# Pacing the indirect row gathers on the gpsimd queue in both layers

A Trainium2 kernel in raw Bass, reviewed for correctness before it was run.

## The reference

~~~python
import numpy as np
import jax
import jax.numpy as jnp
def _softmax(x, axis=-1):
    return jax.nn.softmax(x, axis=axis)
def _gelu(x):
    return jax.nn.gelu(x, approximate=True)
def _silu(x):
    return jax.nn.silu(x)
def _sigmoid(x):
    return jax.nn.sigmoid(x)
def _layernorm(x, axis=-1, eps=1e-05):
    m = jnp.mean(x, axis=axis, keepdims=True)
    v = jnp.var(x, axis=axis, keepdims=True)
    return (x - m) / jnp.sqrt(v + eps)
def _scatter_add(tgt, idx, src, axis=0):
    return tgt.at[idx].add(src)
def _segment_sum(src, seg, n):
    return jax.ops.segment_sum(src, seg, n)
kernel_name = 'mk_gnn_preln_d2_gnn_r8_390278'
def setup_inputs(seed: int=0):
    np.random.seed(seed)
    _w = jnp.asarray
    def _rec_inputs():
        import jax
        import jax.numpy as jnp
        _gk = jax.random.key(seed)
        x = -8.776e-05 + 1 * jax.random.normal(jax.random.fold_in(_gk, 1), (12500, 64), jnp.float32)
        src = jax.random.randint(jax.random.fold_in(_gk, 2), (400000,), 0, 12500, jnp.int32)
        dst = jax.random.randint(jax.random.fold_in(_gk, 3), (400000,), 0, 12500, jnp.int32)
        _o = jnp.argsort(dst, stable=True)
        src = src[_o]
        dst = dst[_o]
        edge_attr_32 = 0.000167468 + 1.0002 * jax.random.normal(jax.random.fold_in(_gk, 11), (400000, 32), jnp.float32)
        return (x, src, dst, edge_attr_32)
    x, src, dst, edge_attr_32 = _rec_inputs()
    def _L0_gnn_setup():
        import jax, jax.numpy as jnp
        import numpy as np
        EPS = 1e-05
        def _layernorm(x, g, b):
            mu = jnp.mean(x, axis=-1, keepdims=True)
            var = jnp.mean((x - mu) ** 2, axis=-1, keepdims=True)
            return (x - mu) * jax.lax.rsqrt(var + EPS) * g + b
        N, E, IN, ED, OUT = (10000, 160000, 64, 32, 64)
        key = jax.random.key(seed)
        ks = jax.random.split(key, 12)
        def lin(k, fan_in, shape):
            bound = 1.0 / np.sqrt(fan_in)
            return jax.random.uniform(k, shape, jnp.float32, -bound, bound)
        return {'node_features': jax.random.normal(ks[0], (N, IN), jnp.float32), 'edge_index': jax.random.randint(ks[1], (2, E), 0, N, jnp.int64), 'edge_features': jax.random.normal(ks[2], (E, ED), jnp.float32), 'W1': lin(ks[3], IN + ED, (IN + ED, OUT)), 'b1': lin(ks[4], IN + ED, (OUT,)), 'g1': jnp.ones((OUT,), jnp.float32), 'be1': jnp.zeros((OUT,), jnp.float32), 'W2': lin(ks[5], OUT, (OUT, OUT)), 'b2': lin(ks[6], OUT, (OUT,)), 'Wu': lin(ks[7], OUT + IN, (OUT + IN, OUT)), 'bu': lin(ks[8], OUT + IN, (OUT,)), 'gn': jnp.ones((OUT,), jnp.float32), 'bn': jnp.zeros((OUT,), jnp.float32)}
    _L0_gnn_all = _L0_gnn_setup()
    _L0_gnn_in = {k: v for k, v in _L0_gnn_all.items() if k in ('W1', 'b1', 'g1', 'be1', 'W2', 'b2', 'Wu', 'bu', 'gn', 'bn')}
    del _L0_gnn_all
    def _L1_gnn_setup():
        import jax, jax.numpy as jnp
        import numpy as np
        EPS = 0.0
        key = jax.random.key(seed)
        ks = jax.random.split(key, 5)
        N, E, D_IN, D_H, D_OUT = (6250, 100000, 64, 256, 64)
        x = jax.random.normal(ks[0], (N, D_IN), dtype=jnp.float32)
        edge_index = jax.random.randint(ks[1], (2, E), 0, N, dtype=jnp.int64)
        W1 = jax.random.normal(ks[2], (D_IN, D_H), dtype=jnp.float32) * (1.0 / np.sqrt(D_IN))
        b1 = jnp.zeros((D_H,), dtype=jnp.float32)
        W2 = jax.random.normal(ks[3], (D_H, D_OUT), dtype=jnp.float32) * (1.0 / np.sqrt(D_H))
        b2 = jnp.zeros((D_OUT,), dtype=jnp.float32)
        return {'x': x, 'edge_index': edge_index, 'W1': W1, 'b1': b1, 'W2': W2, 'b2': b2}
    _L1_gnn_all = _L1_gnn_setup()
    _L1_gnn_in = {k: v for k, v in _L1_gnn_all.items() if k in ('W1', 'b1', 'W2', 'b2')}
    del _L1_gnn_all
    return {'x': x, 'src': src, 'dst': dst, 'edge_attr_32': edge_attr_32, 'L0_gnn_W1': _L0_gnn_in['W1'], 'L0_gnn_b1': _L0_gnn_in['b1'], 'L0_gnn_g1': _L0_gnn_in['g1'], 'L0_gnn_be1': _L0_gnn_in['be1'], 'L0_gnn_W2': _L0_gnn_in['W2'], 'L0_gnn_b2': _L0_gnn_in['b2'], 'L0_gnn_Wu': _L0_gnn_in['Wu'], 'L0_gnn_bu': _L0_gnn_in['bu'], 'L0_gnn_gn': _L0_gnn_in['gn'], 'L0_gnn_bn': _L0_gnn_in['bn'], 'L1_gnn_W1': _L1_gnn_in['W1'], 'L1_gnn_b1': _L1_gnn_in['b1'], 'L1_gnn_W2': _L1_gnn_in['W2'], 'L1_gnn_b2': _L1_gnn_in['b2']}
def reference(x, src, dst, edge_attr_32, L0_gnn_W1, L0_gnn_b1, L0_gnn_g1, L0_gnn_be1, L0_gnn_W2, L0_gnn_b2, L0_gnn_Wu, L0_gnn_bu, L0_gnn_gn, L0_gnn_bn, L1_gnn_W1, L1_gnn_b1, L1_gnn_W2, L1_gnn_b2):
    import jax
    import jax.numpy as jnp
    def _L0_gnn_ref(node_features, edge_index, edge_features, W1, b1, g1, be1, W2, b2, Wu, bu, gn, bn):
        import jax, jax.numpy as jnp
        import numpy as np
        EPS = 1e-05
        def _layernorm(x, g, b):
            mu = jnp.mean(x, axis=-1, keepdims=True)
            var = jnp.mean((x - mu) ** 2, axis=-1, keepdims=True)
            return (x - mu) * jax.lax.rsqrt(var + EPS) * g + b
        src_idx, tgt_idx = (edge_index[0], edge_index[1])
        N = node_features.shape[0]
        src_feats = node_features[src_idx]
        h = jnp.concatenate([src_feats, edge_features], axis=-1)
        h = jax.nn.silu(_layernorm(h @ W1 + b1, g1, be1))
        messages = jax.nn.silu(h @ W2 + b2)
        agg = jax.ops.segment_sum(messages, tgt_idx, num_segments=N)
        combined = jnp.concatenate([agg, node_features], axis=-1)
        updated = jax.nn.silu(combined @ Wu + bu)
        return _layernorm(updated, gn, bn)
    def _L1_gnn_ref(x, edge_index, W1, b1, W2, b2):
        import jax, jax.numpy as jnp
        import numpy as np
        EPS = 0.0
        src, dst = (edge_index[0], edge_index[1])
        msgs = x[src]
        agg = jax.ops.segment_sum(msgs, dst, num_segments=x.shape[0])
        h = (1.0 + EPS) * x + agg
        h = jnp.maximum(h @ W1 + b1, 0.0)
        return h @ W2 + b2
    edge_index = jnp.stack([src, dst])
    h = jnp.maximum(_layernorm(x, axis=-1), 0.0)
    x = x + _L0_gnn_ref(h, edge_index, edge_attr_32, L0_gnn_W1, L0_gnn_b1, L0_gnn_g1, L0_gnn_be1, L0_gnn_W2, L0_gnn_b2, L0_gnn_Wu, L0_gnn_bu, L0_gnn_gn, L0_gnn_bn)
    h = jnp.maximum(_layernorm(x, axis=-1), 0.0)
    x = x + _L1_gnn_ref(h, edge_index, L1_gnn_W1, L1_gnn_b1, L1_gnn_W2, L1_gnn_b2)
    return x
_drawn_inputs = setup_inputs
def setup_inputs(seed=0):
    import zlib
    import numpy as np
    out = dict(_drawn_inputs(seed))
    spreads = {'L0_gnn_g1': (1.0, 0.2),
     'L0_gnn_be1': (0.0, 0.1),
     'L0_gnn_gn': (1.0, 0.2),
     'L0_gnn_bn': (0.0, 0.1),
     'L1_gnn_b1': (0.0, 0.8),
     'L1_gnn_b2': (0.0, 0.8)}
    factors = {'L0_gnn_bu': 2.668}
    for name, (base, spread) in spreads.items():
        noise = np.random.default_rng([zlib.crc32(name.encode()), seed]).standard_normal(out[name].shape)
        drawn = base * np.exp(spread * noise) if base else spread * noise
        out[name] = jnp.asarray(drawn.astype(out[name].dtype))
    for name, factor in factors.items():
        out[name] = (out[name] * factor).astype(out[name].dtype)
    return out
~~~

## The kernel before

This version passed the check below.

Parts that the change does not touch are left out, as marked.

~~~python
import concourse.bass as bass
from concourse import mybir
from contextlib import ExitStack
def build_gnn(nc, x, src, dst, src_dense, dst_dense, edge_pairs, edge_last, W1, b1, g1, be1, W2, b2, Wu, bu, gn, bn, M1, c1, M2, c2, out):
    f32, bf16, f16, i32 = mybir.dt.float32, mybir.dt.bfloat16, mybir.dt.float16, mybir.dt.int32
    ALU = mybir.AluOpType
    ACT = mybir.ActivationFunctionType
    X = mybir.AxisListType.X
    XY = mybir.AxisListType.XY
    EPS = 1e-5
    N, F = x.shape
    ED = edge_last.shape[1]
    BLOCKS, BC = src.shape[1], src.shape[2]
    EB = 128 * BC
    UN = 5
    ROUNDS = BLOCKS // UN
    WIN = 64
    WINDOWS = -(-N // WIN)
    H = M1.shape[1]
    HS = H // 128
    TP = max(t for t in range(1, 129) if N % t == 0)
    T = N // TP
    Q = 4
    CH = 20 if T % 20 == 0 else Q
    CHUNKS = T // CH
    BQ = CH // Q
    PAIRS = -(-BC // 2)
    DENSE, GC = src_dense.shape[1], src_dense.shape[2]
    GP = -(-GC // 2)
    PW = 12
    GW = 128
    BANKS = -(-BLOCKS // 512)
    PER = 512 // GP
    GBANKS = -(-DENSE // PER)
    G0 = ROUNDS - DENSE
    assert GC == UN * BC and G0 == DENSE + 1 and 4 * T <= 512 and PW == 12 and DENSE % 2 == 0
    assert BC % 2 == 1 and BLOCKS % UN == 0 and T % CH == 0 and CH % Q == 0 and F == 64 and ED == 32 and TP * Q <= 512
    ctx = ExitStack()
    with ctx:
        def sb(name, shape, dt=f32):
            return ctx.enter_context(nc.sbuf_tensor(name, shape, dt))
# ... lines 42 to 61 left out
        def sem(name):
            return ctx.enter_context(nc.semaphore(name))
        ptab = nc.dram_tensor("layer0_rows", (N, F), f32, kind="Internal").ap()
        htab = nc.dram_tensor("layer1_rows", (N, F), f32, kind="Internal").ap()
        xtab = nc.dram_tensor("residual_rows", (N, F), f32, kind="Internal").ap()
# ... lines 67 to 106 left out
        OHS = 4
        XB = T * F * 4
# ... lines 109 to 125 left out
        HB = 3
# ... lines 127 to 154 left out
        ps = ctx.enter_context(nc.psum_tensor("ps", [128, 8, 512], f32))
        zp, tp, mp, ag = ([ps[:, 2 * k + i, :] for i in range(2)] for k in range(4))
        x_t = x.rearrange("(t p) f -> p t f", p=TP)
        out_t = out.rearrange("(t p) f -> p t f", p=TP)
        ptab_t = ptab.rearrange("(t p) f -> p t f", p=TP)
        xtab_t = xtab.rearrange("(t p) f -> p t f", p=TP)
        htab_t = htab.rearrange("(t p) f -> p t f", p=TP)
        def bcast(a, n):
            return a.unsqueeze(2).broadcast_to([a.shape[0], a.shape[1], n])
        def per_tile(a, n):
            return a.unsqueeze(1).broadcast_to([a.shape[0], n, a.shape[1]])
        NORM = 15
        def wait(eng, semaphore, value):
            if not isinstance(value, int) or value > 0:
                eng.wait_ge(semaphore, value)
        def repeated(eng, count, body, lead=1):
# ... lines 171 to 175 left out
        def wait_alone(eng, name):
            if name not in turns:
                turns[name] = sem(f"turns_of_{name}")
            eng.sem_inc(turns[name], 1)
        HALF = 6
        RSTD = 12
        def rstd_step(v, k, total, y, t):
            if k == 0:
                return v.tensor_scalar(total, total, 1.0 / F, EPS, ALU.mult, ALU.add)
            if k == 1:
                return v.tensor_scalar(t.bitcast(i32), total.bitcast(i32), 1, None, ALU.logical_shift_right)
            if k == 2:
                return v.tensor_scalar(y.bitcast(i32), t.bitcast(i32), -1.0, float(0x5F3759DF), ALU.mult, ALU.add)
# ... lines 189 to 224 left out
        WL = 16 * 20
        with nc.Block() as block:
# ... lines 227 to 282 left out
            def _(v):
# ... lines 284 to 289 left out
                v.wait_ge(s_iota, 4)
                v.tensor_scalar(ident[:, :], iot[:, :], 0.0, None, ALU.is_equal).then_inc(s_const, 1)
                v.tensor_copy(winf[:, :, :], wint[:, :, :]).then_inc(s_const, 1)
                v.tensor_copy(keyf[:, :], key_i[:, 0:PW * T]).then_inc(s_const, 1)
                v.tensor_copy(lowf[:, :], key_i[:, 0:TP]).then_inc(s_const, 1)
                def chunk(g):
# ... lines 296 to 299 left out
                    wait(v, s_norm, NORM * g + 1)
                    v.tensor_scalar(stat[:, 1, :], stat[:, 0, :], 1.0 / F, None, ALU.mult).then_inc(s_norm, 1)
                    wait(v, s_norm, NORM * g + 2)
                    wait(v, s_pad, g)
# ... lines 304 to 312 left out
                for k, (lo, w) in enumerate(((F, w1n[F:2 * F, :]), (0, w1e[0:ED, 0:F]), (ED, w1e[ED:2 * ED, F:2 * F]),
# ... lines 314 to 316 left out
                    v.wait_ge(s_dstep, 3 * k + 1)
                    v.tensor_scalar(m, m, 1.0 / F, None, ALU.mult).then_inc(s_dstep, 1)
                    v.wait_ge(s_dstep, 3 * k + 2)
                    v.tensor_scalar(w, w, m, None, ALU.subtract).then_inc(s_dstep, 1)
                v.tensor_copy(b2part[:, 0, :], rows[:, 0, :]).then_inc(s_b2, 1)
                for k in range(2):
# ... lines 323 to 385 left out
                v.memset(keys_all[:, DENSE, :], 0.0).then_inc(s_fin, 1)
                v.tensor_scalar(at_int[:, :, :], offs[0:1, :, :], float(T), None, ALU.mult).then_inc(s_dstep, 1)
                v.tensor_copy(number[:, :], number_i[:, :]).then_inc(s_dstep, 1)
                v.wait_ge(s_dstep, nb + 20)
# ... lines 390 to 392 left out
                v.wait_ge(s_dstep, nb + 21)
                v.tensor_scalar(held_all[:, :], held_all[:, :], 0.0, None, ALU.is_gt).then_inc(s_dstep, 1)
                v.tensor_reduce(worst_row[:, :], ag[0][0:1, 0:128], X, ALU.max).then_inc(s_dstep, 1)
                v.wait_ge(s_dstep, nb + 23)
                v.tensor_scalar(flag[:, :], worst_row[:, :], 0.0, None, ALU.is_gt).then_inc(s_dstep, 1)
                v.wait_ge(s_bp, BANKS + 1)
                v.tensor_copy(gb[:, :, :], ag[1][:, 0:3 * F].rearrange("p (k f) -> p k f", k=3)).then_inc(s_dstep, 1)
            @block.scalar
            def _(a):
# ... lines 402 to 411 left out
                    wait(a, s_pr, BQ * g + max(q - 1, 0))
                    a.activation(cols[:, q % 2, :], tp[q % 2][:, 0:Q * TP], ACT.Copy).then_inc(s_cp, 1)
                def table_rows(g, q):
                    wait(a, s_pr, BQ * g + q + 1)
                    wait(a, s_ps[q], 16 * g)
                    a.activation(prow[:, q * Q:(q + 1) * Q, :],
                                 mp[q % 2][0:TP, 0:Q * F].rearrange("p (t f) -> p t f", t=Q),
                                 ACT.Copy).then_inc(s_prc, 1)
                def step(g):
                    last = g - 1
                    for q in range(BQ):
                        if q == min(2, BQ - 1) and not (isinstance(g, int) and g == CHUNKS):
                            square(g)
                        if not isinstance(g, int) or g > 0:
                            columns(last, q)
                            if q:
                                table_rows(last, q - 1)
                    if not isinstance(g, int) or g > 0:
                        table_rows(last, BQ - 1)
                    if not (isinstance(g, int) and g == CHUNKS):
                        relu(g)
                a.wait_ge(s_const, 10)
                repeated(a, CHUNKS, step, 2)
                step(CHUNKS)
            @block.tensor
            def _(pe):
                pe.wait_ge(s_const, 10)
                pe.wait_ge(s_dstep, 12)
                pe.wait_ge(s_b1, 1)
                def turn(g, q):
                    wait(pe, s_cp, BQ * g + max(q - 1, 0))
                    wait_alone(pe, "tensor")
                    for t in range(Q):
                        mm = pe.transpose(tp[q % 2][:, t * TP:(t + 1) * TP], hpad[:, q * Q + t, :],
                                          ident[0:TP, 0:TP])
                    mm.then_inc(s_tr, 1)
                def chunk(g):
                    wait(pe, s_pad, g + 1)
                    turn(g, 0)
                    for q in range(BQ):
                        if q < BQ - 1:
                            turn(g, q + 1)
                        wait(pe, s_cp, BQ * g + q + 1)
                        wait(pe, s_prc, BQ * g + max(q - 1, 0))
                        pe.matmul(mp[q % 2][0:TP, 0:Q * F], ones[:, 0:TP], b1q[:, :, :].rearrange("o t f -> o (t f)"),
                                  start=True, stop=False)
                        for t in range(Q):
                            mm = pe.matmul(mp[q % 2][0:TP, t * F:(t + 1) * F], cols[F:2 * F, q % 2, t * TP:(t + 1) * TP],
                                           w1n[F:2 * F, :], start=False, stop=(t == Q - 1))
                        mm.then_inc(s_pr, 1)
                repeated(pe, CHUNKS - 1, chunk)
                pe.wait_ge(s_dstep, 15)
                for k in range(BANKS):
                    lo, n = 512 * k, min(512, BLOCKS - 512 * k)
                    pe.matmul(ag[k][:, 0:n], ones[:, :], base_row[:, lo:lo + n], start=True, stop=True).then_inc(s_bp, 1)
                for k in range(GBANKS):
                    lo, hi = k * PER, min((k + 1) * PER, DENSE)
                    pe.matmul(zp[k][:, 0:(hi - lo) * GP], ones[:, :],
                              pair_row[:, lo:hi, :].rearrange("o s q -> o (s q)"), start=True, stop=True).then_inc(s_g, 1)
                chunk(CHUNKS - 1)
                pe.wait_ge(s_dstep, 15 + BANKS)
                pe.matmul(ag[1][:, 0:3 * F], ones[:, :], rows[:, 2:5, :].rearrange("o k f -> o (k f)"),
                          start=True, stop=True).then_inc(s_bp, 1)
                pe.wait_ge(s_dstep, 16 + BANKS + 3 * GBANKS + 14)
                pe.transpose(ag[0][0:1, 0:128], worst[:, 6:7], ident[:, :]).then_inc(s_wt, 1)
        def gather(pool, table, n, j, done):
            for c in range(BC):
                pool.indirect_dma_start(
                    out=gat[:, j, c, :], out_offset=None, in_=table[:, :],
                    in_offset=bass.IndirectOffsetOnAxis(ap=idx[:, j, c:c + 1], axis=0)).then_inc(done, 16)
        def edge_products(pe, j):
            for k in range(PAIRS):
                two = 2 * k + 1 < BC
                mm = pe.matmul(zp[j % 2][:, 2 * k * F:(2 * k + 1 + two) * F],
                               ea[0:(1 + two) * ED, j, k * 128:(k + 1) * 128],
                               w1e[0:(1 + two) * ED, 0:(1 + two) * F], start=True, stop=True)
            return mm
        def transposes(pe, j):
            for k in range(PAIRS):
                mm = pe.transpose(tp[j % 2][:, k * 128:(k + 1) * 128],
                                  zn[:, j % 2, 2 * k:2 * k + 2, :].rearrange("p c f -> p (c f)"), ident[:, :])
            return mm
        def second_products(pe, j):
            o = mp[j % 2]
            pe.matmul(o[:, 0:BC * F], ones_b[:, :], b2rep[:, :, :].rearrange("o c f -> o (c f)"),
                      start=True, stop=False, skip_group_check=True)
            for k in range(BC // 2):
                mm = pe.matmul(o[:, k * 128:(k + 1) * 128], hT[:, j, k * 128:(k + 1) * 128], w2d[:, :],
                               start=False, stop=(k == PAIRS - 1), skip_group_check=True)
            if BC % 2:
                k = BC // 2
                mm = pe.matmul(o[:, k * 128:k * 128 + F], hT[0:F, j, k * 128:(k + 1) * 128],
                               w2d[0:F, 0:F], start=False, stop=True, skip_group_check=True)
            return mm
        def window_sums(pe, j, rows_of, to=ag):
            for c in range(BC):
                mm = pe.matmul(to[j % 2][0:F, 0:WIN], rows_of[:, c, :], oh[:, j, c, :],
                               start=(c == 0), stop=(c == BC - 1))
            return mm
        def one_hot(v, j, rel):
            return v.tensor_tensor(oh[:, j, :, :], winf[:, :, :], bcast(rel, WIN), ALU.is_equal)
        def block_of(t, n):
            return t[:, n, :] if isinstance(n, int) else t[:, bass.ds(n, 1), :].rearrange("p o c -> p (o c)")
        def load_edges(sp, n, j, done):
            def of(t):
                return t[n, :, :] if isinstance(n, int) else t[bass.ds(n, 1), :, :].rearrange("o k e -> (o k) e")
            sp.dma_start(ea[:, j, 0:(BC // 2) * 128], of(edge_pairs)).then_inc(done, 16)
            sp.dma_start(ea[0:ED, j, (BC // 2) * 128:], of(edge_last)).then_inc(done, 16)
        def indices(a, n, j):
            return a.activation(idx[:, j, :], block_of(src_all, n), ACT.Copy)
        def add_sums(v, n, j, of=ag):
            b = v.value_load(base_int[0:1, bass.ds(n, 1)], min_val=0, max_val=N)
            to = cT[0:F, bass.ds(b, WIN)]
            return v.tensor_tensor(to, to, of[j % 2][0:F, 0:WIN], ALU.add)
        def before(j):
            return 1 if j == 0 else 2
        def lagged(r, j, lag):
            r2, j2 = r + (j - lag) // UN, (j - lag) % UN
            return r2, j2, r2 * UN + j2
        def there(n):
            return not isinstance(n, int) or 0 <= n < BLOCKS
        def rounds(eng, step, lag, lead=1):
            for j in range(lead * UN):
                step(j // UN, j % UN)
            with eng.Fori(lead, ROUNDS - 1) as r:
                for j in range(UN):
                    step(r, j)
            for j in range(UN + lag):
                step(ROUNDS - 1, j)
        def flagged(eng):
            return eng.value_load(flag[0:1, 0:1], min_val=0, max_val=1)
        g_idx = sem("l0_index_ready")
        g_ea = [sem(f"l0_edges_loaded{j}") for j in range(UN)]
        g_gat = [sem(f"l0_rows_gathered{j}") for j in range(UN)]
        g_ep = sem("l0_edge_products")
        g_z = sem("l0_z_ready")
        g_sq = sem("l0_z_squared")
        g_red = sem("l0_squares_summed")
        g_ra = sem("l0_rstd_first_steps")
        g_rb = sem("l0_rstd_last_steps")
        g_n = sem("l0_z_normalised")
        g_t = sem("l0_z_transposed")
        g_h = sem("l0_hidden_ready")
        g_m = sem("l0_second_products")
        g_msg = sem("l0_messages_ready")
        g_oh = sem("l0_one_hot_ready")
        g_sum = sem("l0_window_summed")
        g_add = sem("l0_sums_added")
        with nc.Block() as block:
            @block.sync
            def _(sp):
                def step(r, j):
                    n = r * UN + j
                    wait(sp, g_ep, n - UN + 1)
                    load_edges(sp, n, j, g_ea[j])
                with sp.If(flagged(sp) == 0):
                    rounds(sp, step, 0)
            @block.gpsimd
            def _(pool):
                def step(r, j):
                    n = r * UN + j
                    wait(pool, g_idx, n + 1)
                    wait(pool, g_z, n - UN + 1)
                    wait_alone(pool, "gpsimd")
                    gather(pool, ptab, n, j, g_gat[j])
                with pool.If(flagged(pool) == 0):
                    rounds(pool, step, 0)
            @block.tensor
            def _(pe):
                def step(r, j):
                    _, s, n = lagged(r, j, 3)
                    if there(n):
                        wait(pe, g_n, n + 1)
                        wait(pe, g_h, n + 1 - before(s))
                        transposes(pe, s).then_inc(g_t, 1)
                    _, s, n = lagged(r, j, 4)
                    if there(n):
                        wait(pe, g_h, n + 1)
                        wait(pe, g_msg, n + 1 - before(s))
                        second_products(pe, s).then_inc(g_m, 1)
                    q, s, n = lagged(r, j, -1)
                    if there(n):
                        wait(pe, g_ea[s], q * 32 + 32)
                        wait(pe, g_z, n + 1 - before(s))
                        edge_products(pe, s).then_inc(g_ep, 1)
                    _, s, n = lagged(r, j, 5)
                    if there(n):
                        wait(pe, g_msg, n + 1)
                        wait(pe, g_oh, n + 1)
                        wait(pe, g_add, n + 1 - before(s))
                        window_sums(pe, s, msg[:, s, :, :]).then_inc(g_sum, 1)
                pe.wait_ge(s_zero, 1)
                with pe.If(flagged(pe) == 0):
                    pe.wait_ge(g_ea[0], 32)
                    edge_products(pe, 0).then_inc(g_ep, 1)
                    rounds(pe, step, 5, lead=2)
            @block.scalar
            def _(a):
                def step(r, j):
                    _, s, n = lagged(r, j, 0)
                    if there(n):
                        wait(a, g_z, n + 1)
                        wait(a, g_red, n + 1 - before(s))
                        a.activation(sq[:, s % 2, :, :], zb[:, s, :, :], ACT.Square).then_inc(g_sq, 1)
                        if there(n + UN):
                            indices(a, n + UN, s).then_inc(g_idx, 1)
                    _, s, n = lagged(r, j, 3)
                    if there(n):
                        wait(a, g_t, n + 1)
                        wait(a, g_m, n + 1 - UN)
                        a.activation(hT[:, s, :], tp[s % 2][:, 0:PAIRS * 128], ACT.Silu,
                                     bias=gcol[:, 1:2], scale=gcol[:, 0:1]).then_inc(g_h, 1)
                    _, s, n = lagged(r, j, 4)
                    if there(n):
                        wait(a, g_m, n + 1)
                        wait(a, g_sum, n + 1 - UN)
                        a.activation(msg[:, s, :, :], mp[s % 2][:, 0:BC * F].rearrange("p (c f) -> p c f", c=BC),
                                     ACT.Silu).then_inc(g_msg, 1)
                with a.If(flagged(a) == 0):
                    for j in range(UN):
                        indices(a, j, j).then_inc(g_idx, 1)
                    rounds(a, step, 4, lead=2)
            @block.vector
            def _(v):
                def first_step(k, s, n):
                    if there(n):
                        wait(v, g_ra if k else g_red, n * HALF + k if k else n + 1)
                        rstd_step(v, k, st[:, s, 0, :], st[:, s, 1, :], st[:, s, 2, :]).then_inc(g_ra, 1)
                def last_step(k, s, n):
                    if there(n):
                        wait(v, g_rb if k else g_ra, n * HALF + (k if k else HALF))
                        rstd_step(v, HALF + k, st[:, s, 0, :], st[:, s, 1, :], st[:, s, 2, :]).then_inc(g_rb, 1)
                def step(r, j):
                    q, s, n = lagged(r, j, 0)
                    _, s1, n1 = lagged(r, j, 1)
                    _, s2, n2 = lagged(r, j, 2)
                    _, s3, n3 = lagged(r, j, 3)
                    _, s6, n6 = lagged(r, j, 6)
                    last_step(0, s2, n2)
                    first_step(0, s1, n1)
                    if there(n):
                        wait(v, g_ep, n + 1)
                        wait(v, g_gat[s], q * (16 * BC) + 16 * BC)
                        wait(v, g_n, n + 1 - UN)
                        v.tensor_tensor(zb[:, s, :, :], zp[s % 2][:, 0:BC * F].rearrange("p (c f) -> p c f", c=BC),
# ... lines 657 to 683 left out
                with v.If(flagged(v) == 0):
                    rounds(v, step, 6, lead=2)
        def general(layer, table):
            def gsem(name):
                return sem(f"general{layer}_{name}")
# ... lines 689 to 699 left out
            def gpsimd(pool):
                with pool.Fori(0, BLOCKS) as n:
                    pool.wait_ge(x_idx, n + 1)
                    wait_alone(pool, "gpsimd")
                    gather(pool, table, n, 0, x_gat)
            def scalar(a):
                with a.Fori(0, BLOCKS) as n:
# ... lines 707 to 736 left out
            def vector(v):
# ... lines 738 to 740 left out
                with v.Fori(0, BLOCKS) as n:
# ... lines 742 to 754 left out
                    with v.Fori(0, WINDOWS) as w:
                        k = n * WINDOWS + w
                        v.wait_ge(x_rel, k * 2 + n + 1)
                        v.tensor_scalar(reln[:, :], dst_n[:, :], wbase[:, :], None, ALU.subtract).then_inc(x_rel, 1)
                        v.wait_ge(x_rel, k * 2 + n + 2)
                        v.wait_ge(x_sum, k + 1)
                        one_hot(v, 0, reln[:, :]).then_inc(x_oh, 1)
                        v.tensor_scalar(wbase[:, :], wbase[:, :], float(WIN), None, ALU.add).then_inc(x_rel, 1)
                        v.wait_ge(x_sum, k + 2)
                        v.wait_ge(x_add, k + 1)
# ... lines 765 to 769 left out
            with nc.Block() as block:
# ... lines 771 to 787 left out
                def _(v):
                    with v.If(flagged(v) != 0):
                        vector(v)
        general(0, ptab)
        u_w = sem("update_columns_ready")
        u_u = sem("update_products")
# ... lines 794 to 809 left out
        with nc.Block() as block:
            @block.gpsimd
            def _(pool):
# ... lines 813 to 817 left out
                def chunk(g):
                    for q in range(BQ):
                        wait(pool, u_u, BQ * g + max(q - 1, 0))
                        pool.tensor_copy(cols[:, q % 2, :],
                                         cT[:, bass.ds(g * (CH * TP) + q * Q * TP, Q * TP)]).then_inc(u_w, 1)
                    if not isinstance(g, int) or g > 1:
                        low_part(g - 2)
                repeated(pool, CHUNKS, chunk, 2)
# ... lines 826 to 828 left out
            def _(pe):
# ... lines 830 to 848 left out
                def step(g):
                    update(g)
                    if not isinstance(g, int) or g > 0:
                        turn_rows(g - 1)
                repeated(pe, CHUNKS, step, 2)
                turn_rows(CHUNKS - 1)
            @block.scalar
            def _(a):
# ... lines 857 to 881 left out
                def step(g):
                    if not isinstance(g, int) or g > 0:
                        square(g - 1, 0)
                    silu(g)
                    if not isinstance(g, int) or g > 1:
                        middle_part(g - 2)
                    if not isinstance(g, int) or g > 0:
                        square(g - 1, 1)
                        table_rows(g - 1)
# ... lines 891 to 897 left out
            def _(v):
                def mean_of(of, base):
                    v.tensor_reduce(stat[:, 0, :], of, X, ALU.add).then_inc(u_v, 1)
                    v.wait_ge(u_v, base + 1)
                    v.tensor_scalar(stat[:, 1, :], stat[:, 0, :], 1.0 / F, None, ALU.mult).then_inc(u_v, 1)
                    v.wait_ge(u_v, base + 2)
                def scale(base, g, k):
# ... lines 905 to 915 left out
                def chunk(g):
# ... lines 917 to 921 left out
                    v.tensor_tensor(xc[:, :, :], upd[:, :, :], bcast(stat[:, 1, :], F), ALU.subtract).then_inc(u_c, 1)
                    if not isinstance(g, int) or g > 0:
                        without_high(g - 1)
                    scale(first, g, 0)
                    wait(v, u_v, second)
                    v.tensor_tensor(xc[:, :, :], xc[:, :, :], per_tile(gb[0:TP, 0, :], CH), ALU.mult).then_inc(u_x, 1)
                    wait(v, u_x, 3 * g + 1)
                    v.tensor_tensor(xc[:, :, :], xc[:, :, :], per_tile(gb[0:TP, 1, :], CH), ALU.add).then_inc(u_x, 1)
                    wait(v, u_x, 3 * g + 2)
                    v.tensor_tensor(xg, xg, xc[:, :, :], ALU.add).then_inc(u_x, 1)
                    wait(v, u_x, 3 * g + 3)
                    wait_alone(v, "vector")
                    mean_of(xg, second)
                    v.tensor_tensor(xc[:, :, :], xg, bcast(stat[:, 1, :], F), ALU.subtract).then_inc(u_c, 1)
                    scale(second, g, 1)
                repeated(v, CHUNKS, chunk, 2)
                without_high(CHUNKS - 1)
            @block.sync
            def _(sp):
                def chunk(g):
                    wait(sp, u_x, 3 * g + 3)
                    sp.dma_start(xtab_t[:, bass.ds(g * CH, CH), :], xs[:, bass.ds(g * CH, CH), :]).then_inc(u_xst, 16)
                    wait(sp, u_h, g + 1)
                    sp.dma_start(htab_t[:, bass.ds(g * CH, CH), :], prow[:, :, :]).then_inc(u_st, 16)
                repeated(sp, CHUNKS, chunk)
                sp.wait_ge(u_st, 16 * CHUNKS)
                sp.wait_ge(u_xst, 16 * CHUNKS)
        k_idx = sem("l1_index_ready")
        k_gat = [sem(f"l1_rows_gathered{j}") for j in range(UN)]
        k_oh = sem("l1_one_hot_ready")
        k_sum = sem("l1_window_summed")
        k_add = sem("l1_sums_added")
        d_zero = sem("counts_zeroed")
        d_load = sem("group_keys_loaded")
        d_half = sem("column_keys_compared")
        d_key = sem("column_one_hots_ready")
        d_use = sem("columns_multiplied")
        d_first = sem("pair_first_node_added")
        d_copy = sem("pair_nodes_copied")
        d_sum = sem("group_summed")
        d_raw = sem("group_sums_copied")
        d_turn = sem("group_sums_turned")
        d_add = sem("group_sums_added")
        WT = PW // 3 * T
        built = [ps[:TP, 3 * k:3 * k + 3, 0:WT] for k in range(2)]
        wide = ps[:, 6, 0:3 * F]
        turned = ps[0:F, 7, 128:128 + GW]
        agl = [ps[:, 7, :]] * 2
        PARTS = 12
        def two(body):
            def both(e):
                body(2 * e, 0)
                body(2 * e + 1, 1)
            return both
        def columns_back(c):
            return OHS if c >= OHS else c + GC - max(k for k in range(GC) if k % OHS == c)
        def group_of(t, d):
            return t[:, d, :] if isinstance(d, int) else t[:, bass.ds(d, 1), :].rearrange("p o c -> p (o c)")
        with nc.Block() as block:
            @block.gpsimd
            def _(pool):
                def step(r, j):
                    n = r * UN + j
                    wait(pool, k_idx, n + 1)
                    wait(pool, k_sum, n - UN + 1)
                    wait_alone(pool, "gpsimd")
                    gather(pool, htab, n, j, k_gat[j])
                def both(r):
                    for j in range(UN):
                        step(r, j)
                with pool.If(flagged(pool) == 0):
                    repeated(pool, G0, both)
            @block.scalar
            def _(a):
                def index(r, j):
                    n = r * UN + j
                    wait(a, k_sum, n - UN + 1)
                    indices(a, n, j).then_inc(k_idx, 1)
                def raw_sums(d):
                    wait(a, d_sum, d + 1)
                    wait(a, d_turn, d)
                    held = held_all[:, d:d + 1] if isinstance(d, int) else held_all[:, bass.ds(d, 1)]
                    a.activation(raw[:, :], wide, ACT.Copy, scale=held).then_inc(d_raw, 1)
                def both(d, s):
                    for q in range(GP):
                        at = a.value_load(group_of(at_int, d)[:, q:q + 1], min_val=0, max_val=GW * T)
                        wait(a, d_use, d * GC + min(2 * q + 2, GC))
                        if q == 0:
                            wait(a, d_sum, d - 1)
                        pair = built[(s * GP + q) % 2]
                        wait(a, d_copy, (d * GP + q) * 2)
                        a.activation(cnt[:, s, bass.ds(at + WT, 2 * WT)].rearrange("p (b k) -> p b k", b=2),
                                     pair[:, 1:3, :], ACT.Copy).then_inc(d_copy, 1)
                        wait(a, d_first, d * GP + q + 1)
                        a.activation(cnt[:, s, bass.ds(at + T, WT - T)], pair[:, 0, T:WT], ACT.Copy).then_inc(d_copy, 1)
                        if q % 2 == 1 and q < 2 * UN:
                            index(d + 1, q // 2)
                    if not (isinstance(d, int) and d == 0):
                        raw_sums(d - 1)
                with a.If(flagged(a) == 0):
                    for j in range(UN):
                        index(0, j)
                    a.wait_ge(d_zero, 1)
                    repeated(a, DENSE // 2, two(both))
                    raw_sums(DENSE - 1)
            @block.tensor
            def _(pe):
                def sums(r, j):
                    n = r * UN + j
                    wait(pe, k_gat[j], r * (16 * BC) + 16 * BC)
                    wait(pe, k_oh, n + 1)
                    wait(pe, k_add, n)
                    if j == 0:
                        wait(pe, d_add, r - 1)
                    window_sums(pe, j, gat[:, j, :, :], agl).then_inc(k_sum, 1)
                def product(d, s, lo, hi):
                    if lo == 0:
                        wait(pe, d_first, d * GP + GP)
                        wait(pe, d_copy, (d * GP + GP) * 2)
                        wait(pe, d_raw, d)
                    for t in range(lo, hi):
                        mm = pe.matmul(wide, cnt[:, s, t:t + (GW - 1) * T + 1:T],
                                       hparts[:, t, :, :].rearrange("p k f -> p (k f)"), start=(t == 0), stop=(t == T - 1))
                    if hi == T:
                        mm.then_inc(d_sum, 1)
                def turn(d):
                    wait(pe, d_raw, d + 1)
                    wait(pe, k_add, (d + 2) * UN)
                    wait(pe, d_add, d)
                    for k in range(3):
                        mm = pe.matmul(turned, raw[:, k * F:(k + 1) * F], ident[:, :], start=(k == 0), stop=(k == 2))
                    mm.then_inc(d_turn, 1)
                def both(d, s):
                    for q in range(GP):
                        wait(pe, d_first, d * GP + q - 1)
                        wait(pe, d_copy, (d * GP + q - 1) * 2)
                        for c in range(2 * q, min(2 * q + 2, GC)):
# ... lines 1059 to 1063 left out
                            mm.then_inc(d_use, 1)
                        if q % 2 == 1 and q < 2 * UN:
                            sums(d, q // 2)
                        if q == 0 and not (isinstance(d, int) and d < 2):
                            turn(d - 2)
                        if not (isinstance(d, int) and d == 0):
                            if 1 <= q <= PARTS:
                                product(d - 1, 1 - s, (q - 1) * T // PARTS, q * T // PARTS)
# ... lines 1072 to 1079 left out
            def _(v):
# ... lines 1081 to 1113 left out
                def both(d, s):
                    wait(v, d_load, d + 1)
                    for c in range(GC):
                        wait(v, d_use, d * GC + c + 1 - columns_back(c))
                        v.tensor_scalar(ohk[:, c % OHS, :], keyf[:, :], keys[:, c:c + 1], None, ALU.is_equal)\
                         .then_inc(d_half, 1)
                        v.tensor_scalar(ohl[:, c % OHS, 0:TP], lowf[:, :], keys[:, GC + c:GC + c + 1], None, ALU.is_equal)\
                         .then_inc(d_key, 1)
                        if c % 2 == 1 and c > 1:
                            add_first(d, s, c // 2 - 1)
                        if c == 1 and not (isinstance(d, int) and d == 0):
                            add_first(d - 1, 1 - s, GP - 1)
                        if c == 4 and not (isinstance(d, int) and d < 2):
                            add_group(d - 2)
                        if c % 4 == 2 and c // 4 < UN - 1:
                            one_hots(d, c // 4 + 1)
                        if c % 4 == 2 and c >= 6:
                            add_block(d, c // 4 - 1)
                    wait(v, d_key, d * GC + GC)
# ... lines 1133 to 1135 left out
                with v.If(flagged(v) == 0):
# ... lines 1137 to 1148 left out
                    add_group(DENSE - 1)
        general(1, htab)
        e_h = sem("mlp_hidden_products")
        e_r = sem("mlp_hidden_ready")
# ... lines 1153 to 1159 left out
        BATCHES = T // Q
# ... lines 1161 to 1165 left out
        with nc.Block() as block:
# ... lines 1167 to 1174 left out
            def _(pe):
# ... lines 1176 to 1183 left out
                def chunk(g):
                    for q, b in batches(g):
                        wait(pe, e_r, HS * (b + 1 - slot_back(q, HB)))
                        for h in range(HS):
                            pe.matmul(hp[q % HB][h], m1[:, h * 128:(h + 1) * 128],
                                      cT[0:F, bass.ds(b * (Q * TP), Q * TP)], start=True, stop=True).then_inc(e_h, 1)
                        if not (isinstance(b, int) and b == 0):
                            second((q - 1) % BQ, b - 1)
                repeated(pe, CHUNKS, chunk)
# ... lines 1193 to 1222 left out
BLOCK_COLUMNS = 5
INPUTS = ["x", "src", "dst", "src_dense", "dst_dense", "edge_pairs", "edge_last", "L0_gnn_W1", "L0_gnn_b1", "L0_gnn_g1", "L0_gnn_be1", "L0_gnn_W2", "L0_gnn_b2",
          "L0_gnn_Wu", "L0_gnn_bu", "L0_gnn_gn", "L0_gnn_bn", "L1_gnn_W1", "L1_gnn_b1", "L1_gnn_W2", "L1_gnn_b2"]
def kernel(x, src, dst, edge_attr_32, **weights):
# ... lines 1227 to 1229 left out
    E, ED = edge_attr_32.shape
# ... lines 1231 to 1247 left out
    args = [nc.dram_tensor(f"in_{n}", arrays[n].shape, mybir.dt.from_np(arrays[n].dtype), kind="ExternalInput").ap()
            for n in INPUTS]
    out = nc.dram_tensor("out", arrays["x"].shape, mybir.dt.float32, kind="ExternalOutput").ap()
# ... lines 1251 to 1254 left out
~~~

## The change

The change limits how many indirect gather DMAs the gpsimd queue has outstanding. `gather` takes an optional `paced` callback that runs before each column's DMA and waits until the gather issued `AHEAD = 2` places earlier has been counted on its slot's semaphore. For the first two columns of a block the callback looks back at the previous block's slot through `lagged(r, j, 1)`. Both the layer 0 and layer 1 gathers use it, while the general fallback path keeps the unpaced form.

~~~diff
--- before.py
+++ after.py
@@ -473,10 +473,13 @@
                 pe.matmul(ag[1][:, 0:3 * F], ones[:, :], rows[:, 2:5, :].rearrange("o k f -> o (k f)"),
                           start=True, stop=True).then_inc(s_bp, 1)
                 pe.wait_ge(s_dstep, 16 + BANKS + 3 * GBANKS + 14)
                 pe.transpose(ag[0][0:1, 0:128], worst[:, 6:7], ident[:, :]).then_inc(s_wt, 1)
-        def gather(pool, table, n, j, done):
+        AHEAD = 2
+        def gather(pool, table, n, j, done, paced=None):
             for c in range(BC):
+                if paced:
+                    paced(c)
                 pool.indirect_dma_start(
                     out=gat[:, j, c, :], out_offset=None, in_=table[:, :],
                     in_offset=bass.IndirectOffsetOnAxis(ap=idx[:, j, c:c + 1], axis=0)).then_inc(done, 16)
         def edge_products(pe, j):
@@ -572,9 +575,15 @@
                     n = r * UN + j
                     wait(pool, g_idx, n + 1)
                     wait(pool, g_z, n - UN + 1)
                     wait_alone(pool, "gpsimd")
-                    gather(pool, ptab, n, j, g_gat[j])
+                    def paced(c):
+                        if c >= AHEAD:
+                            wait(pool, g_gat[j], r * (16 * BC) + 16 * (c + 1 - AHEAD))
+                        elif not (isinstance(n, int) and n == 0):
+                            q, s, _ = lagged(r, j, 1)
+                            wait(pool, g_gat[s], q * (16 * BC) + 16 * (BC + c + 1 - AHEAD))
+                    gather(pool, ptab, n, j, g_gat[j], paced)
                 with pool.If(flagged(pool) == 0):
                     rounds(pool, step, 0)
             @block.tensor
             def _(pe):
@@ -984,9 +993,15 @@
                     n = r * UN + j
                     wait(pool, k_idx, n + 1)
                     wait(pool, k_sum, n - UN + 1)
                     wait_alone(pool, "gpsimd")
-                    gather(pool, htab, n, j, k_gat[j])
+                    def paced(c):
+                        if c >= AHEAD:
+                            wait(pool, k_gat[j], r * (16 * BC) + 16 * (c + 1 - AHEAD))
+                        elif not (isinstance(n, int) and n == 0):
+                            q, s, _ = lagged(r, j, 1)
+                            wait(pool, k_gat[s], q * (16 * BC) + 16 * (BC + c + 1 - AHEAD))
+                    gather(pool, htab, n, j, k_gat[j], paced)
                 def both(r):
                     for j in range(UN):
                         step(r, j)
                 with pool.If(flagged(pool) == 0):
~~~

## The check

The check is the build for the chip, then a run in the instruction-level simulator with its race detector on. The run must end, and the outputs must be finite and agree with the reference within bounds. The ways it can end:

A. it passes
B. a data race: two accesses to the same memory (SBUF, PSUM or DRAM) that nothing orders, a PSUM bank conflict among them
C. a semaphore race: a wait that different increments can meet, or an increment or clear that is not ordered with a wait and can change what the wait sees
D. deadlock or hang: instructions wait on each other for ever, whether the build finds the cycle, the simulator stops, or the run times out
E. NaN or inf turns up in an output or on the way
F. wrong values: finite, but they differ from the reference by more than the check allows
G. a read of memory that was never written or still holds another tile's data, or an access out of bounds
H. the build refuses the kernel: no space, an operand or instruction that the hardware rules do not allow, or a check of the builder such as low-precision accumulation
I. the chip stops the program with an error

## The review, before the run

Sizes used: `BLOCK_COLUMNS = 5`, so BC = 5, UN = 5 and GC = 25. A block of 640 edges gives 625 blocks and 125 rounds.

**Data buffers.** `gat[:, j, c, :]` is written by the same DMAs as before.
- Reuse is still guarded by `wait(pool, g_z, n - UN + 1)` in layer 0 and `wait(pool, k_sum, n - UN + 1)` in layer 1.
- `idx[:, j, :]` is still guarded by `g_idx` and `k_idx`.
- The consumers still wait for a whole block, `q * (16 * BC) + 16 * BC` in layer 0 and `r * (16 * BC) + 16 * BC` in layer 1. No reader uses a column on a partial count, so no new data race, stale read or numeric change appears.

**Indices of the new waits.**
- At r = 0, j = 0, the `n == 0` test skips columns 0 and 1.
- At j = 0 with r ≥ 1, `lagged` gives slot 4 of round r - 1, the block issued just before.
- At j ≥ 1 it gives slot j - 1 of the same round.
- In every case the awaited total has already been issued: at most 16·c this round for the own slot, or 16·BC for the previous one. The largest value is 125·80 = 10000.

**Deadlock.** Pool waits only on DMAs it has already issued, and nothing else has to move for those to finish. Fewer gathers in flight slows the consumers but closes no cycle. `general` passes no `paced`, so its path is unchanged.

**Build.** The closure is called at once within its own `step`, so late binding does no harm. Register expressions such as `r * 80 + 16` have the same form as existing wait values. One difference remains: `wait_alone` used to sit between the last wait and the gathers, and the new waits now stand directly before `indirect_dma_start`. The visible lines do not show whether that matters.

**Semaphore meaning, the least trusted place.** Every gather of a block increments the same `g_gat[j]` by 16. Take block 0.
- Columns 0 and 1 are issued with no wait between them.
- Before column 2, Pool waits for `g_gat[0]` ≥ 0 + 16·(2 + 1 - 2) = 16.
- Two DMAs of +16 are then in flight on that semaphore, so the maximum is 32. Either can supply the 16, or a mixture of their per-engine +1 writes can.
- Before column 3 the wait is 32 of a possible 48. Column 2 was released without knowing which of 0 and 1 had landed, so the ambiguity carries on. Before column 4 it is 48 of 64.
- For the next block, column 0 waits for 16·(BC - 1) = 64 on the previous slot, where all 80 have been issued. Only the column 1 wait, for the full 80, is unambiguous.

Being on one gpsimd queue does not settle the order. The Trainium skill's DMA page ("DMA: Bandwidth & Descriptors") says completion is not FIFO per issuing engine. It also says two in-flight DMAs sharing a semaphore let a wait for the first pass on the second's increments. It asks for one semaphore per in-flight slot.

The previous version fits that rule in every wait shown. `g_gat`, `g_ea`, `k_gat` and `s_ps` are split per slot. Where several DMAs share a semaphore, only the full count is awaited: 32 for `load_edges`, 16·BC for a gather, and `16 * CHUNKS` for `u_xst`. The partial waits are new, and they occur in the first block of layer 0.

The wait only throttles, so values would stay correct. A detector that asks which increments met a wait should still object. `AHEAD = 1` would remove the ambiguity, as would separate semaphores for the gathers in flight. The main way this passes is a detector that treats DMAs of one queue as completing in order.

Chances: A 24%, B 4%, C 63%, D 3%, E 0.5%, F 1%, G 0.5%, H 3%, I 1%.

Forecast: C.

## The result

The version failed with a semaphore race.

~~~text
SemaphoreRace: Pool (I-1038) waits for semaphore $138 l0_rows_gathered0 >= 16, which can be met by Pool (I-1032) (incremented it to 16) and also by Pool (I-1035) (incremented it to 32): on hardware the wait may pass after either.
~~~

## The repair

A later version passed the same check. Against the failing version:

~~~diff
--- before.py
+++ after.py
@@ -469,25 +469,33 @@
                     pe.matmul(zp[k][:, 0:(hi - lo) * GP], ones[:, :],
                               pair_row[:, lo:hi, :].rearrange("o s q -> o (s q)"), start=True, stop=True).then_inc(s_g, 1)
                 chunk(CHUNKS - 1)
                 pe.wait_ge(s_dstep, 15 + BANKS)
                 pe.matmul(ag[1][:, 0:3 * F], ones[:, :], rows[:, 2:5, :].rearrange("o k f -> o (k f)"),
                           start=True, stop=True).then_inc(s_bp, 1)
                 pe.wait_ge(s_dstep, 16 + BANKS + 3 * GBANKS + 14)
                 pe.transpose(ag[0][0:1, 0:128], worst[:, 6:7], ident[:, :]).then_inc(s_wt, 1)
         AHEAD = 2
-        def gather(pool, table, n, j, done, paced=None):
+        def gather(pool, table, n, j, done):
             for c in range(BC):
-                if paced:
-                    paced(c)
                 pool.indirect_dma_start(
                     out=gat[:, j, c, :], out_offset=None, in_=table[:, :],
                     in_offset=bass.IndirectOffsetOnAxis(ap=idx[:, j, c:c + 1], axis=0)).then_inc(done, 16)
+        def paced_gather(pool, table, n, j, landed):
+            for c in range(BC):
+                wait(pool, landed[(c - AHEAD) % BC], n * 16 + (16 if c >= AHEAD else 0))
+                wait_alone(pool, "gpsimd")
+                pool.indirect_dma_start(
+                    out=gat[:, j, c, :], out_offset=None, in_=table[:, :],
+                    in_offset=bass.IndirectOffsetOnAxis(ap=idx[:, j, c:c + 1], axis=0)).then_inc(landed[c], 16)
+        def gathered(eng, n, landed):
+            for c in range(BC - AHEAD, BC):
+                wait(eng, landed[c], n * 16 + 16)
         def edge_products(pe, j):
             for k in range(PAIRS):
                 two = 2 * k + 1 < BC
                 mm = pe.matmul(zp[j % 2][:, 2 * k * F:(2 * k + 1 + two) * F],
                                ea[0:(1 + two) * ED, j, k * 128:(k + 1) * 128],
                                w1e[0:(1 + two) * ED, 0:(1 + two) * F], start=True, stop=True)
             return mm
         def transposes(pe, j):
             for k in range(PAIRS):
@@ -539,19 +547,19 @@
             with eng.Fori(lead, ROUNDS - 1) as r:
                 for j in range(UN):
                     step(r, j)
             for j in range(UN + lag):
                 step(ROUNDS - 1, j)
         def flagged(eng):
             return eng.value_load(flag[0:1, 0:1], min_val=0, max_val=1)
         g_idx = sem("l0_index_ready")
         g_ea = [sem(f"l0_edges_loaded{j}") for j in range(UN)]
-        g_gat = [sem(f"l0_rows_gathered{j}") for j in range(UN)]
+        g_gat = [sem(f"l0_column{c}_gathered") for c in range(BC)]
         g_ep = sem("l0_edge_products")
         g_z = sem("l0_z_ready")
         g_sq = sem("l0_z_squared")
         g_red = sem("l0_squares_summed")
         g_ra = sem("l0_rstd_first_steps")
         g_rb = sem("l0_rstd_last_steps")
         g_n = sem("l0_z_normalised")
         g_t = sem("l0_z_transposed")
         g_h = sem("l0_hidden_ready")
@@ -570,25 +578,19 @@
                 with sp.If(flagged(sp) == 0):
                     rounds(sp, step, 0)
             @block.gpsimd
             def _(pool):
                 def step(r, j):
                     n = r * UN + j
                     wait(pool, g_idx, n + 1)
                     wait(pool, g_z, n - UN + 1)
                     wait_alone(pool, "gpsimd")
-                    def paced(c):
-                        if c >= AHEAD:
-                            wait(pool, g_gat[j], r * (16 * BC) + 16 * (c + 1 - AHEAD))
-                        elif not (isinstance(n, int) and n == 0):
-                            q, s, _ = lagged(r, j, 1)
-                            wait(pool, g_gat[s], q * (16 * BC) + 16 * (BC + c + 1 - AHEAD))
-                    gather(pool, ptab, n, j, g_gat[j], paced)
+                    paced_gather(pool, ptab, n, j, g_gat)
                 with pool.If(flagged(pool) == 0):
                     rounds(pool, step, 0)
             @block.tensor
             def _(pe):
                 def step(r, j):
                     _, s, n = lagged(r, j, 3)
                     if there(n):
                         wait(pe, g_n, n + 1)
                         wait(pe, g_h, n + 1 - before(s))
@@ -654,19 +656,19 @@
                     q, s, n = lagged(r, j, 0)
                     _, s1, n1 = lagged(r, j, 1)
                     _, s2, n2 = lagged(r, j, 2)
                     _, s3, n3 = lagged(r, j, 3)
                     _, s6, n6 = lagged(r, j, 6)
                     last_step(0, s2, n2)
                     first_step(0, s1, n1)
                     if there(n):
                         wait(v, g_ep, n + 1)
-                        wait(v, g_gat[s], q * (16 * BC) + 16 * BC)
+                        gathered(v, n, g_gat)
                         wait(v, g_n, n + 1 - UN)
                         v.tensor_tensor(zb[:, s, :, :], zp[s % 2][:, 0:BC * F].rearrange("p (c f) -> p c f", c=BC),
                                         gat[:, s, :, :], ALU.add).then_inc(g_z, 1)
                     last_step(1, s2, n2)
                     first_step(1, s1, n1)
                     if there(n3):
                         wait(v, g_sum, n3 + 1 - UN)
                         one_hot(v, s3, block_of(rel_all, n3)).then_inc(g_oh, 1)
                     last_step(2, s2, n2)
@@ -950,19 +952,19 @@
                 def chunk(g):
                     wait(sp, u_x, 3 * g + 3)
                     sp.dma_start(xtab_t[:, bass.ds(g * CH, CH), :], xs[:, bass.ds(g * CH, CH), :]).then_inc(u_xst, 16)
                     wait(sp, u_h, g + 1)
                     sp.dma_start(htab_t[:, bass.ds(g * CH, CH), :], prow[:, :, :]).then_inc(u_st, 16)
                 repeated(sp, CHUNKS, chunk)
                 sp.wait_ge(u_st, 16 * CHUNKS)
                 sp.wait_ge(u_xst, 16 * CHUNKS)
         k_idx = sem("l1_index_ready")
-        k_gat = [sem(f"l1_rows_gathered{j}") for j in range(UN)]
+        k_gat = [sem(f"l1_column{c}_gathered") for c in range(BC)]
         k_oh = sem("l1_one_hot_ready")
         k_sum = sem("l1_window_summed")
         k_add = sem("l1_sums_added")
         d_zero = sem("counts_zeroed")
         d_load = sem("group_keys_loaded")
         d_half = sem("column_keys_compared")
         d_key = sem("column_one_hots_ready")
         d_use = sem("columns_multiplied")
         d_first = sem("pair_first_node_added")
@@ -988,25 +990,19 @@
             return t[:, d, :] if isinstance(d, int) else t[:, bass.ds(d, 1), :].rearrange("p o c -> p (o c)")
         with nc.Block() as block:
             @block.gpsimd
             def _(pool):
                 def step(r, j):
                     n = r * UN + j
                     wait(pool, k_idx, n + 1)
                     wait(pool, k_sum, n - UN + 1)
                     wait_alone(pool, "gpsimd")
-                    def paced(c):
-                        if c >= AHEAD:
-                            wait(pool, k_gat[j], r * (16 * BC) + 16 * (c + 1 - AHEAD))
-                        elif not (isinstance(n, int) and n == 0):
-                            q, s, _ = lagged(r, j, 1)
-                            wait(pool, k_gat[s], q * (16 * BC) + 16 * (BC + c + 1 - AHEAD))
-                    gather(pool, htab, n, j, k_gat[j], paced)
+                    paced_gather(pool, htab, n, j, k_gat)
                 def both(r):
                     for j in range(UN):
                         step(r, j)
                 with pool.If(flagged(pool) == 0):
                     repeated(pool, G0, both)
             @block.scalar
             def _(a):
                 def index(r, j):
                     n = r * UN + j
@@ -1037,19 +1033,19 @@
                     for j in range(UN):
                         index(0, j)
                     a.wait_ge(d_zero, 1)
                     repeated(a, DENSE // 2, two(both))
                     raw_sums(DENSE - 1)
             @block.tensor
             def _(pe):
                 def sums(r, j):
                     n = r * UN + j
-                    wait(pe, k_gat[j], r * (16 * BC) + 16 * BC)
+                    gathered(pe, n, k_gat)
                     wait(pe, k_oh, n + 1)
                     wait(pe, k_add, n)
                     if j == 0:
                         wait(pe, d_add, r - 1)
                     window_sums(pe, j, gat[:, j, :, :], agl).then_inc(k_sum, 1)
                 def product(d, s, lo, hi):
                     if lo == 0:
                         wait(pe, d_first, d * GP + GP)
                         wait(pe, d_copy, (d * GP + GP) * 2)
~~~

## Which parts matter

Each of these was run through the same check:

- only the part of the repair at lines 485 to 485 (from `def edge_products(pe, j):`) of the failing version: failed with a semaphore race, as before
- only the part of the repair at lines 959 to 959 (from `k_gat = [sem(f"l1_rows_gathered{j}") for j in range(UN)]`) of the failing version: failed with a semaphore race, as before
- the repair without its part at lines 478 to 481 (from `def gather(pool, table, n, j, done, paced=None):`) of the failing version: passed the check
- the repair without its part at lines 663 to 663 (from `wait(v, g_gat[s], q * (16 * BC) + 16 * BC)`) of the failing version: passed the check
- the repair without its part at lines 959 to 959 (from `k_gat = [sem(f"l1_rows_gathered{j}") for j in range(UN)]`) of the failing version: passed the check

## Why

**The fault.** All five gathers of a block increment one semaphore by 16, through `gather(pool, ptab, n, j, g_gat[j], paced)`. The new callback then waits for partial totals on that semaphore: `wait(pool, g_gat[j], r * (16 * BC) + 16 * (c + 1 - AHEAD))`.

The message can be counted out. A wait for 16 on `l0_rows_gathered0` comes only from r = 0, j = 0, c = 2, since 0 + 16·(2 + 1 - 2) = 16. The other branch never asks for less than 64. At n = 0 that branch is skipped, so columns 0 and 1 are issued with no pacing wait between them.

These two gathers are the first two increments of the semaphore. They are the ones reported as "incremented it to 16" and "incremented it to 32". Both can be in flight when column 2 waits, and nothing orders their completion. Either can satisfy the wait.

By the same arithmetic column 3 waits for 32 of 48 and column 4 for 48 of 64. Column 0 of the next block waits for 64 of 80. Layer 1 repeats the pattern on `k_gat`; the message does not reach it.

**What removes it.** `paced_gather` increments `landed[c]`, one semaphore per column, and waits on `landed[(c - AHEAD) % BC]`. Columns 0 and 1 of block 0 have no such wait. Before any other gather c of block n, exactly one gather has been issued on the awaited semaphore beyond what Pool had already confirmed. That gather is the one issued two places earlier.

The next increment of a given semaphore is issued five gathers later, after Pool has waited for the previous one. So no semaphore has two increments in flight, and the depth of two is kept. This is a cure, because each wait now names one gather.

The helpers must also be called. Inserting only the part before `def edge_products(pe, j):` failed as before. The Pool call sites that replace the closures were not run separately, but they are what puts the helpers to use.

**What is not needed.**
- Dropping `paced` from `gather` is clean-up: the repair without it passed.
- The new `k_gat` line is a renaming: UN and BC are both 5, so either line makes five semaphores. Alone it failed; the repair without it passed. The `g_gat` line has the same form; leaving it out was not run.
- Vector's `gathered(v, n, g_gat)` was not needed either.

The last case works because UN equals BC. The old wait, `q * (16 * BC) + 16 * BC` on `g_gat[s]`, now asks column s for 16·(5q + 5), which is column s of block 5q + 4. That is the end of the round, so Vector waits longer than needed. At s = 4, column 3 of that block has already been awaited at s = 3.

No deadlock follows: Pool needs `g_z` only up to 5q to gather block 5q + 4. `gathered` asks for just the last two columns of the right block. Columns 0 to 2 follow because columns 2, 3 and 4 were issued after Pool saw columns 0, 1 and 2 land.

**Not settled.** No run isolates the `wait_alone(pool, "gpsimd")` that `paced_gather` puts after each pacing wait. No run repairs only one layer. No run isolates Tensor's change to `gathered`.

## On a chip

The ambiguity exists on a chip: the Trainium skill's page "DMA: Bandwidth & Descriptors" says that nothing orders DMAs across the 16 engines and that two DMAs in flight on one semaphore can fill each other's count. By the code, the values should still be right, because `zb` in layer 0 and the window sums in layer 1 wait for the slot's full count, 80 per round; only the pacing would be released without knowing which gather had landed. No chip run is shown.

## The review in hindsight

The review was right, in letter and in place. The deciding step was to put numbers on block 0: columns 0 and 1 are issued without a wait, column 2 waits for 16, and "Two DMAs of +16 are then in flight on that semaphore, so the maximum is 32." The message names the same semaphore, threshold and pair of totals.

It also did not accept the shared gpsimd queue as an ordering, and it kept the full-count waits of the previous version apart from the new partial ones. Its remark that separate semaphores would remove the ambiguity is the form the repair took. Its other suggestion, `AHEAD = 1`, was not run.

Its doubt about `wait_alone` remains open. The repair adds that call before every paced gather, but no run tests it alone.

## What to carry to other kernels

When a change adds a wait on a DMA semaphore, compare the awaited total with the most that can have been issued before the wait passes. If more can have been issued than is awaited, ask which DMAs are still in flight; if two of them can supply the count, the checker can report a semaphore race even when the wait only sets the pace.

To keep k DMAs in flight and wait for each one by itself, give them different semaphores and confirm each one before the next DMA on its semaphore is issued. Issuing them from one queue is no substitute for that.
